# Order of query transposes and attention matmuls on the tensor engine, and the accumulator-reuse wait in the layer loop, of a fused gated cross-attention and expert layer

A Trainium2 kernel in raw Bass, reviewed for correctness before it was run.

## The reference

~~~python
import numpy as np
import jax
import jax.numpy as jnp
def _softmax(x, axis=-1):
    return jax.nn.softmax(x, axis=axis)
def _gelu(x):
    return jax.nn.gelu(x, approximate=True)
def _silu(x):
    return jax.nn.silu(x)
def _sigmoid(x):
    return jax.nn.sigmoid(x)
def _layernorm(x, axis=-1, eps=1e-05):
    m = jnp.mean(x, axis=axis, keepdims=True)
    v = jnp.var(x, axis=axis, keepdims=True)
    return (x - m) / jnp.sqrt(v + eps)
def _scatter_add(tgt, idx, src, axis=0):
    return tgt.at[idx].add(src)
def _segment_sum(src, seg, n):
    return jax.ops.segment_sum(src, seg, n)
kernel_name = 'mk_flamingo_gated_d1_seqx_r4_5ab9d2'
def setup_inputs(seed: int=0):
    np.random.seed(seed)
    _w = jnp.asarray
    def _rec_inputs():
        import jax
        import jax.numpy as jnp
        _rk = jax.random.key(seed)
        x = -0.000125 + 0.9999 * jax.random.normal(jax.random.fold_in(_rk, 1), (2, 512, 1024), jnp.float32)
        _lenS = 512 - jax.random.randint(jax.random.fold_in(_rk, 7), (2,), 0, max(1, 512 // 4) + 1, jnp.int32)
        _lenS2 = 1024 - jax.random.randint(jax.random.fold_in(_rk, 8), (2,), 0, max(1, 1024 // 4) + 1, jnp.int32)
        _ctx_4096P = jax.random.normal(jax.random.fold_in(_rk, 11), (2, 16, 1024), jnp.float32)
        _ctx_4096c = jax.random.dirichlet(jax.random.fold_in(_rk, 511), 0.3 * jnp.ones((16,), jnp.float32), (2, 1024))
        _ctx_4096t = jnp.einsum('bsk,bkd->bsd', _ctx_4096c, _ctx_4096P)
        _ctx_4096t = _ctx_4096t * jax.lax.rsqrt(jnp.mean(jnp.square(_ctx_4096t)) + 1e-12) * 0.953939
        ctx_4096 = -5.72187e-05 + 0.999849 * (_ctx_4096t + 0.3 * jax.random.normal(jax.random.fold_in(_rk, 611), (2, 1024, 1024), jnp.float32))
        _g = jax.random.normal(jax.random.fold_in(_rk, 9001), (2, 1), jnp.float32)
        _g = jnp.sign(_g) * jnp.maximum(jnp.abs(_g), 1.0) + (_g == 0) * 1.0
        g_xattn = _g[0]
        g_ffn = _g[1]
        return (x, ctx_4096, g_xattn, g_ffn)
    x, ctx_4096, g_xattn, g_ffn = _rec_inputs()
    def _L0_xattn_setup():
        import jax, jax.numpy as jnp
        import numpy as np
        QMIN = 0.0
        QMAX = 255.0
        def fake_quant(x, scale, zp):
            s = scale.reshape(())
            z = zp.reshape(())
            q = jnp.clip(jnp.round(x / s + z), QMIN, QMAX)
            return (q - z) * s
        key = jax.random.key(seed)
        k1, k2 = jax.random.split(key)
        B, M, K, N = (4, 512, 1024, 1024)
        x1 = jax.random.normal(k1, (B, M, K), dtype=jnp.float32)
        x2 = jax.random.normal(k2, (B, K, N), dtype=jnp.float32)
        x1_scale = jnp.full((1,), 8.0 / 255.0, dtype=jnp.float32)
        x1_zp = jnp.full((1,), 128.0, dtype=jnp.float32)
        x2_scale = jnp.full((1,), 8.0 / 255.0, dtype=jnp.float32)
        x2_zp = jnp.full((1,), 128.0, dtype=jnp.float32)
        return {'x1': x1, 'x2': x2, 'x1_scale': x1_scale, 'x1_zp': x1_zp, 'x2_scale': x2_scale, 'x2_zp': x2_zp}
    _L0_xattn_all = _L0_xattn_setup()
    _L0_xattn_in = {k: v for k, v in _L0_xattn_all.items() if k in ('x1_scale', 'x1_zp', 'x2_scale', 'x2_zp')}
    del _L0_xattn_all
    def _L0_ffn_setup():
        import jax, jax.numpy as jnp
        import numpy as np
        def sparsemax(z):
            E = z.shape[-1]
            z_sorted = -jnp.sort(-z, axis=-1)
            z_cum = jnp.cumsum(z_sorted, axis=-1)
            k = jnp.arange(1, E + 1, dtype=z.dtype)
            support = 1.0 + k * z_sorted > z_cum
            k_z = jnp.sum(support, axis=-1, keepdims=True)
            tau_sum = jnp.take_along_axis(z_cum, k_z.astype(jnp.int32) - 1, axis=-1)
            tau = (tau_sum - 1.0) / k_z.astype(z.dtype)
            return jnp.maximum(z - tau, 0.0)
        key = jax.random.key(seed)
        ks = jax.random.split(key, 6)
        B, S, D_IN, D_OUT, E, R = (8, 512, 1024, 1024, 8, 16)
        x = jax.random.normal(ks[0], (B, S, D_IN), dtype=jnp.float32)
        W_base = jax.random.normal(ks[1], (D_OUT, D_IN), dtype=jnp.float32) * D_IN ** (-0.5)
        b_base = jax.random.normal(ks[2], (D_OUT,), dtype=jnp.float32) * 0.01
        W_router = jax.random.normal(ks[3], (E, D_IN), dtype=jnp.float32) * D_IN ** (-0.5)
        b_router = jnp.zeros((E,), dtype=jnp.float32)
        lora_A = jax.random.normal(ks[4], (E, D_IN, R), dtype=jnp.float32) * D_IN ** (-0.5)
        lora_B = jnp.zeros((E, R, D_OUT), dtype=jnp.float32)
        return {'x': x, 'W_base': W_base, 'b_base': b_base, 'W_router': W_router, 'b_router': b_router, 'lora_A': lora_A, 'lora_B': lora_B}
    _L0_ffn_all = _L0_ffn_setup()
    _L0_ffn_in = {k: v for k, v in _L0_ffn_all.items() if k in ('W_base', 'b_base', 'W_router', 'b_router', 'lora_A', 'lora_B')}
    del _L0_ffn_all
    return {'x': x, 'ctx_4096': ctx_4096, 'g_xattn': g_xattn, 'g_ffn': g_ffn, 'L0_xattn_x1_scale': _L0_xattn_in['x1_scale'], 'L0_xattn_x1_zp': _L0_xattn_in['x1_zp'], 'L0_xattn_x2_scale': _L0_xattn_in['x2_scale'], 'L0_xattn_x2_zp': _L0_xattn_in['x2_zp'], 'L0_ffn_W_base': _L0_ffn_in['W_base'], 'L0_ffn_b_base': _L0_ffn_in['b_base'], 'L0_ffn_W_router': _L0_ffn_in['W_router'], 'L0_ffn_b_router': _L0_ffn_in['b_router'], 'L0_ffn_lora_A': _L0_ffn_in['lora_A'], 'L0_ffn_lora_B': _L0_ffn_in['lora_B']}
def reference(x, ctx_4096, g_xattn, g_ffn, L0_xattn_x1_scale, L0_xattn_x1_zp, L0_xattn_x2_scale, L0_xattn_x2_zp, L0_ffn_W_base, L0_ffn_b_base, L0_ffn_W_router, L0_ffn_b_router, L0_ffn_lora_A, L0_ffn_lora_B):
    import jax
    import jax.numpy as jnp
    def _L0_xattn_ref(x1, x2, x1_scale, x1_zp, x2_scale, x2_zp):
        import jax, jax.numpy as jnp
        import numpy as np
        QMIN = 0.0
        QMAX = 255.0
        def fake_quant(x, scale, zp):
            s = scale.reshape(())
            z = zp.reshape(())
            q = jnp.clip(jnp.round(x / s + z), QMIN, QMAX)
            return (q - z) * s
        q1 = fake_quant(x1, x1_scale, x1_zp)
        q2 = fake_quant(x2, x2_scale, x2_zp)
        return jnp.matmul(q1, q2)
    def _L0_ffn_ref(x, W_base, b_base, W_router, b_router, lora_A, lora_B):
        import jax, jax.numpy as jnp
        import numpy as np
        def sparsemax(z):
            E = z.shape[-1]
            z_sorted = -jnp.sort(-z, axis=-1)
            z_cum = jnp.cumsum(z_sorted, axis=-1)
            k = jnp.arange(1, E + 1, dtype=z.dtype)
            support = 1.0 + k * z_sorted > z_cum
            k_z = jnp.sum(support, axis=-1, keepdims=True)
            tau_sum = jnp.take_along_axis(z_cum, k_z.astype(jnp.int32) - 1, axis=-1)
            tau = (tau_sum - 1.0) / k_z.astype(z.dtype)
            return jnp.maximum(z - tau, 0.0)
        base_out = jnp.einsum('bsd,od->bso', x, W_base) + b_base
        logits = jnp.einsum('bsd,ed->bse', x, W_router) + b_router
        weights = sparsemax(logits)
        h = jnp.einsum('bsd,edr->bser', x, lora_A)
        expert_out = jnp.einsum('bser,bse,ero->bso', h, weights, lora_B)
        return base_out + expert_out
    x = x + jnp.tanh(g_xattn[0]) * _L0_xattn_ref(_layernorm(x, axis=-1), ctx_4096, L0_xattn_x1_scale, L0_xattn_x1_zp, L0_xattn_x2_scale, L0_xattn_x2_zp)
    x = x + jnp.tanh(g_ffn[0]) * _L0_ffn_ref(_layernorm(x, axis=-1), L0_ffn_W_base, L0_ffn_b_base, L0_ffn_W_router, L0_ffn_b_router, L0_ffn_lora_A, L0_ffn_lora_B)
    return x
_drawn_inputs = setup_inputs
def setup_inputs(seed=0):
    import zlib
    import numpy as np
    out = dict(_drawn_inputs(seed))
    spreads = {'L0_ffn_b_router': (0.0, 0.8), 'L0_ffn_lora_B': (0.0, 0.572)}
    factors = {'L0_ffn_b_base': 64.0, 'L0_ffn_W_router': 4.44, 'L0_ffn_lora_A': 4.023}
    for name, (base, spread) in spreads.items():
        noise = np.random.default_rng([zlib.crc32(name.encode()), seed]).standard_normal(out[name].shape)
        drawn = base * np.exp(spread * noise) if base else spread * noise
        out[name] = jnp.asarray(drawn.astype(out[name].dtype))
    for name, factor in factors.items():
        out[name] = (out[name] * factor).astype(out[name].dtype)
    return out
~~~

## The kernel before

This version failed with a data race:

~~~text
PsumBankConflict: PSUM bank conflict (core 0): DVE READ(acc10) and the earlier PE WRITE(acc10) both use PSUM bank 3, partitions 0-31, and nothing orders them: the earlier instruction is PE instruction #76 and engine DVE is only synchronized with PE instructions through #63. Two engines may not access one 2048-byte PSUM bank within the same 32-partition quadrant at the same time, reads included and whether or not their bytes overlap (here partitions 0-127 on PE and 0-127 on DVE): the bank is one single-ported RAM per partition and the hardware does not arbitrate. On trn2 the NEFF runs to completion and NRT reports TRAINIUM_NC_ERROR_TYPE_PSUM_COLLISION (NRT_EXEC_COMPLETED_WITH_ERR, code 1004), a colliding read can return corrupted data and a colliding Activation or DVE write is mostly dropped; measured for every pairing of a PE write, an Activation read or write and a DVE read or write in one block, clean across quadrants and across banks. Order the two with a semaphore wait, or put them on different banks. (neuron-cc's scheduler fences such pairs, in a pass concourse does not run; Tile serializes the accesses to each PSUM bank.)
Prior Instruction I-998 :  PE Matmult out=[dt.float32@acc10_set:[[512, 128], [1, 512]]] in=[dt.float16@ctxq_set+3072:[[16384, 128], [1, 512]], dt.float16@qT_set+1408:[[2048, 128], [1, 128]]] start_tensor_calc=False stop_tensor_calc=False tile_size=(128, 128) tile_position=(0, 0) 
[cut]
~~~

~~~python
import concourse.bass as bass
from concourse import mybir
from contextlib import ExitStack
FP32 = mybir.dt.float32
FP32R = mybir.dt.float32r
FP16 = mybir.dt.float16
UINT8 = mybir.dt.uint8
INT32 = mybir.dt.int32
ALU = mybir.AluOpType
ACT = mybir.ActivationFunctionType
AX = mybir.AxisListType
P = 128
HALF = 512
EPS = 1e-5
MID = 128.0
N_SCALARS = 6
RING = 6
def flamingo_layer(nc, x, ctx, scalars, weights, b_base, lora_b, out):
    B, S, D = x.shape
    KC = D // P
    TILES = B * S // P
    TPB = S // P
    PAIRS = TILES // 2
    NH = D // HALF
    WC = weights.shape[1]
    ARW = WC - D
    ER = lora_b.shape[0]
    E = ARW - ER
    R = ER // E
    WIDE = 400
    CUTS = [0, WC - 2 * WIDE, WC - WIDE, WC]
    G = len(CUTS) - 1
    FIRST, SECOND, THIRD = range(G)
    HWT_AT = HALF - P
    assert CUTS[1] <= HWT_AT and ARW < CUTS[1]
    def group_cols(g):
        at = max(CUTS[g], ARW)
        return slice(at - ARW, CUTS[g + 1] - ARW), slice(at - CUTS[g], CUTS[g + 1] - CUTS[g])
    x_rows = x.rearrange("b (t p) d -> p (b t) d", p=P)
    out_rows = out.rearrange("b (t p) d -> p (b t) d", p=P)
    ctx_rows = ctx.rearrange("b (k p) n -> p b k n", p=P)
    w_rows = weights.rearrange("(k p) c -> p k c", p=P)
    KP = KC // 2
    items = [("ctx", b, k) for b in range(B) for k in range(KC)]
    items += [("w", g, kp) for g in (FIRST, SECOND) for kp in range(KP)]
    items += [("lb", 0, 0)] + [("w", THIRD, kp) for kp in range(KP)]
    FIRST_W = B * KC
    N_W = len(items) - FIRST_W
    BY_VECTOR = KP + 2
    with ExitStack() as stack:
        def sb(name, shape, dt):
            return stack.enter_context(nc.sbuf_tensor(name, shape, dt))
        def pb(name, shape, dt):
            return stack.enter_context(nc.psum_tensor(name, shape, dt))
        def sem(name):
            return stack.enter_context(nc.semaphore(name))
        xs = sb("xs", [P, TILES, D], FP32)
        ring = sb("ring", [P, RING, D], FP32)
        ctx_u8 = sb("ctx_u8", [P, 2, D], UINT8)
        ctxq = sb("ctxq", [P, B, KC, D], FP16)
        q_u8 = sb("q_u8", [P, 2, D], UINT8)
        q_16 = sb("q_16", [P, 2, D], FP16)
        qT = sb("qT", [P, 2, KC, P], FP16)
        col_term = sb("col_term", [P, B, D], FP32)
        w_hi = sb("w_hi", [P, KC, WC], FP32R)
        w_lo = sb("w_lo", [P, KC, WC], FP32R)
        lb_hi = sb("lb_hi", [P, D], FP32R)
        lb_lo = sb("lb_lo", [P, D], FP32R)
        xT_hi = sb("xT_hi", [P, 2, KC, P], FP32R)
        xT_lo = sb("xT_lo", [P, 2, KC, P], FP32R)
        hwT_hi = sb("hwT_hi", [P, P], FP32R)
        hwT_lo = sb("hwT_lo", [P, P], FP32R)
        late = ctxq[:, 0, :, :].rearrange("p k n -> p (k n)").bitcast(FP32)
        xn = late[:, 0:2 * D].rearrange("p (i d) -> p i d", i=2)
        bias = late[:, 2 * D:3 * D]
        hw = late[:, 3 * D:3 * D + ER]
        ident16 = sb("ident16", [P, P], FP16)
        ident32 = sb("ident32", [P, P], FP32)
        ones16 = sb("ones16", [P, P], FP16)
        sc = sb("sc", [P, N_SCALARS + E], FP32)
        cc = sb("cc", [P, 12], FP32)
        th = sb("th", [P, 2], FP32)
        inv_k = sb("inv_k", [P, E], FP32)
        ones_e = sb("ones_e", [P, E], FP32)
        rowsum = sb("rowsum", [P, TILES], FP32)
        row_term = sb("row_term", [P, TILES], FP32)
        stats = sb("stats", [P, 2, NH, 6], FP32)
        mv = sb("mv", [P, 2, 2], FP32)
        var_e = sb("var_e", [P, 2], FP32)
        rs = sb("rs", [P, 2], FP32)
        sd = sb("sd", [P, 2], FP32)
        qa = sb("qa", [P, 2, 2], FP32)
        qm = sb("qm", [P, 2, 2], FP32)
        stats2 = sb("stats2", [P, 2, NH, 6], FP32)
        mv2 = sb("mv2", [P, 2, 2], FP32)
        var2 = sb("var2", [P, 2], FP32)
        rs2 = sb("rs2", [P, 2], FP32)
        minus_half = sb("minus_half", [P, 2], FP32)
        lg = sb("lg", [P, E], FP32)
        lg_sorted = sb("lg_sorted", [P, E], FP32)
        cum = sb("cum", [P, E], FP32)
        cand = sb("cand", [P, E], FP32)
        tau = sb("tau", [P, 1], FP32)
        ew = sb("ew", [P, E], FP32)
        S1, Z1, S2, Z2 = (sc[:, i:i + 1] for i in range(4))
        b_router = sc[:, N_SCALARS:N_SCALARS + E]
        INV1, INV2, NZS1, C, D1, D2, CD1, CD2, NKZ1, SS = (cc[:, i:i + 1] for i in range(10))
        TX, TF = th[:, 0:1], th[:, 1:2]
        acc = [[pb(f"acc{s}{n}", [P, HALF], FP32) for n in range(G)] for s in range(2)]
        xbank = [pb(f"xbank{n}", [P, HALF], FP32) for n in range(NH)]
        qbank = acc[0][2][:, :].bitcast(FP16).rearrange("p (k c) -> p k c", c=P)
        def first_bank(t):
            bank = acc[t % 2][FIRST]
            return bank[:, 0:ER], bank[:, ER:ARW], bank[:, HWT_AT:HWT_AT + P]
        small_in = sem("small_in")
        x_in = [sem(f"x_in{p}") for p in range(PAIRS)]
        ring_in = [sem(f"ring_in{s}") for s in range(RING)]
        tanh_ready = sem("tanh_ready")
        consts_ready = sem("consts_ready")
        ident_zero = sem("ident_zero")
        ident_ready = sem("ident_ready")
        bias_ready = sem("bias_ready")
        vec = sem("vec")
        ctx_rounded = [sem("ctx_rounded0"), sem("ctx_rounded1")]
        ctx_ready = sem("ctx_ready")
        q_rounded = sem("q_rounded")
        q16_ready = sem("q16_ready")
        q_turned = sem("q_turned")
        qT_ready = sem("qT_ready")
        attn_half = sem("attn_half")
        added = sem("added")
        colsum_done = sem("colsum_done")
        col_ready = sem("col_ready")
        w_hi_done = sem("w_hi_done")
        w_lo_done = [sem("w_lo_done_v"), sem("w_lo_done_g")]
        moments = sem("moments")
        q_scale = sem("q_scale")
        rows_ready = sem("rows_ready")
        moments2 = sem("moments2")
        rs2_ready = sem("rs2_ready")
        gp = sem("gp")
        xn_ready = sem("xn_ready")
        biased = sem("biased")
        x_turned = sem("x_turned")
        xT_hi_done = sem("xT_hi_done")
        xT_lo_done = sem("xT_lo_done")
        first_done = sem("first_done")
        hw_ready = sem("hw_ready")
        hw_turned = sem("hw_turned")
        hwT_hi_done = sem("hwT_hi_done")
        hwT_lo_done = sem("hwT_lo_done")
        layer_part = sem("layer_part")
        stored = sem("stored")
        block = stack.enter_context(nc.Block())
        def ring_ready(eng, i):
            eng.wait_ge(ring_in[i % RING], 16 * (i // RING + 1))
        def low_ready(eng, i):
            n = i - FIRST_W + 1
            eng.wait_ge(w_lo_done[0], min(n, BY_VECTOR))
            if n > BY_VECTOR:
                eng.wait_ge(w_lo_done[1], n - BY_VECTOR)
        def ring_part(i):
            kind, g, _ = items[i]
            slot = ring[:, i % RING, :]
            if kind == "w":
                width = CUTS[g + 1] - CUTS[g]
                return slot[:, 0:2 * width].rearrange("p (k c) -> p k c", c=width)
            return slot
        def split_out(i):
            kind, g, kp = items[i]
            if kind == "lb":
                return lb_hi[:, :], lb_lo[:, :]
            at = (slice(None), slice(2 * kp, 2 * kp + 2), slice(CUTS[g], CUTS[g + 1]))
            return w_hi[at], w_lo[at]
        LB_ITEM = FIRST_W + 2 * KP
        def w_item(g, kp):
            return FIRST_W + g * KP + kp + (g == THIRD)
        X_AFTER = {2: 1, KC + 1: 2, KC + 5: 3}
        @block.sync
        def _(sp):
            sp.dma_start(sc[:, :], scalars).then_inc(small_in, 16)
            sp.dma_start(xs[:, 0:2, :], x_rows[:, 0:2, :]).then_inc(x_in[0], 16)
            for i, (kind, a, b) in enumerate(items):
                j = i - RING
                if j >= FIRST_W:
                    low_ready(sp, j)
                elif j >= 0:
                    sp.wait_ge(ctx_rounded[j // KC], j % KC + 1)
                if kind == "ctx":
                    src = ctx_rows[:, a, b, :]
                elif kind == "lb":
                    src = lora_b
                else:
                    src = w_rows[:, 2 * b:2 * b + 2, CUTS[a]:CUTS[a + 1]]
                sp.dma_start(ring_part(i), src).then_inc(ring_in[i % RING], 16)
                if i in X_AFTER:
                    p = X_AFTER[i]
                    sp.dma_start(xs[:, 2 * p:2 * p + 2, :], x_rows[:, 2 * p:2 * p + 2, :]).then_inc(x_in[p], 16)
                if i == FIRST_W + KP:
                    sp.wait_ge(attn_half, NH * TPB)
                    sp.dma_start(bias[:, :], b_base.partition_broadcast(P)).then_inc(small_in, 16)
            (c1, _), (c2, _), (c3, _) = (group_cols(g) for g in range(G))
            early, late_cols = slice(c1.start, c2.stop), c3
            for t in range(TILES):
                for cols, n in ((early, 2), (late_cols, 3)):
                    sp.wait_ge(added, NH * TILES + G * t + n)
                    sp.dma_start(out_rows[:, t, cols], xs[:, t, cols]).then_inc(stored, 16)
            sp.wait_ge(stored, 16 * TILES * 2)
        @block.gpsimd
        def _(pool):
            pool.memset(ident16[:, :], 0.0).then_inc(ident_zero, 1)
            pool.memset(ident32[:, :], 0.0).then_inc(ident_zero, 1)
            pool.memset(ones16[:, :], 1.0).then_inc(ident_ready, 1)
            pool.wait_ge(ident_zero, 2)
            for m in (ident16, ident32):
                pool.affine_select(out=m[:, :], in_=m[:, :], compare_op=ALU.not_equal, fill=1.0, base=0,
                                   pattern=[[-1, P]], channel_multiplier=1).then_inc(ident_ready, 1)
            pool.memset(minus_half[:, :], -0.5).then_inc(gp, 1)
            step = [1]
            def then_wait(ins):
                step[0] += 1
                ins.then_inc(gp, 1)
                pool.wait_ge(gp, step[0])
            def q_scales(p):
                pool.wait_ge(moments, p + 1)
                then_wait(pool.tensor_scalar(var_e[:, :], mv[:, :, 1], 1.0, EPS, ALU.mult, ALU.add))
                then_wait(pool.tensor_tensor(rs[:, :], var_e[:, :], minus_half[:, :], ALU.pow))
                pool.tensor_scalar(qa[:, p % 2, :], rs[:, :], INV1, 1.0, ALU.mult, ALU.mult)
                then_wait(pool.tensor_tensor(sd[:, :], var_e[:, :], rs[:, :], ALU.mult))
                for i in range(2):
                    ins = pool.tensor_scalar(qm[:, p % 2, i:i + 1], sd[:, i:i + 1], NZS1, mv[:, i, 0:1],
                                             ALU.mult, ALU.add)
                ins.then_inc(q_scale, 1)
            def ctx_to_16(b, k):
                pool.wait_ge(ctx_rounded[b], k + 1)
                pool.tensor_scalar(ctxq[:, b, k, :], ctx_u8[:, k % 2, :], 1.0, -MID, ALU.mult, ALU.add)\
                    .then_inc(ctx_ready, 1)
            def rsqrt2(t):
                i = slice(t % 2, t % 2 + 1)
                pool.wait_ge(moments2, t + 1)
                then_wait(pool.tensor_scalar(var2[:, i], mv2[:, t % 2, 1:2], 1.0, EPS, ALU.mult, ALU.add))
                pool.tensor_tensor(rs2[:, i], var2[:, i], minus_half[:, 0:1], ALU.pow).then_inc(rs2_ready, 1)
            def add_bias(t):
                pool.wait_ge(xn_ready, t + 1)
                pool.tensor_tensor(xs[:, t, :], xs[:, t, :], bias[:, :], ALU.add).then_inc(biased, 1)
            def low_part(i):
                pool.wait_ge(w_hi_done, i - FIRST_W + 1)
                hi, lo = split_out(i)
                pool.tensor_tensor(lo, ring_part(i), hi.bitcast(FP32), ALU.subtract).then_inc(w_lo_done[1], 1)
            pool.wait_ge(consts_ready, 1)
            q_scales(0)
            for k in range(4):
                ctx_to_16(0, k)
            q_scales(1)
            for k in range(4, KC):
                ctx_to_16(0, k)
            for k in range(2):
                ctx_to_16(1, k)
            rsqrt2(0)
            rsqrt2(1)
            for k in range(2, 4):
                ctx_to_16(1, k)
            q_scales(2)
            for k in range(4, KC):
                ctx_to_16(1, k)
            q_scales(3)
            for i in range(FIRST_W + BY_VECTOR, len(items)):
                low_part(i)
            pool.wait_ge(bias_ready, 1)
            for t in range(2):
                add_bias(t)
            for t in range(2, TILES):
                rsqrt2(t)
                add_bias(t)
        @block.scalar
        def _(act):
            act.wait_ge(small_in, 16)
            act.activation(th[:, :], sc[:, 4:6], ACT.Tanh).then_inc(tanh_ready, 1)
            def q_to_16(t):
                act.wait_ge(q_rounded, t + 1)
                if t >= 2:
                    act.wait_ge(q_turned, t - 1)
                act.activation(q_16[:, t % 2, :], q_u8[:, t % 2, :], ACT.Copy,
                               accum_out=rowsum[:, t:t + 1]).then_inc(q16_ready, 1)
            def q_out(t):
                act.wait_ge(q_turned, t + 1)
                if t >= 2:
                    act.wait_ge(attn_half, NH * (t - 1))
                act.activation(qT[:, t % 2, :, :], qbank[:, :, :], ACT.Copy, bias=-MID).then_inc(qT_ready, 1)
            def col_out(b):
                act.wait_ge(colsum_done, b + 1)
                for n in range(NH):
                    act.activation(col_term[:, b, n * HALF:(n + 1) * HALF], xbank[n][:, :], ACT.Copy, scale=CD1)\
                       .then_inc(col_ready, 1)
            def round_ctx(b, k):
                i = b * KC + k
                ring_ready(act, i)
                act.wait_ge(ctx_ready, i - 1)
                act.activation(ctx_u8[:, k % 2, :], ring_part(i), ACT.Identity, bias=Z2, scale=INV2)\
                   .then_inc(ctx_rounded[b], 1)
            def high_part(i):
                hi, _ = split_out(i)
                ring_ready(act, i)
                act.activation(hi, ring_part(i), ACT.Copy).then_inc(w_hi_done, 1)
            act.wait_ge(consts_ready, 1)
            q_to_16(0)
            q_to_16(1)
            q_out(0)
            q_out(1)
            q_to_16(2)
            q_to_16(3)
            col_out(0)
            q_out(2)
            for k in range(KC // 2):
                round_ctx(1, k)
            q_out(3)
            for k in range(KC // 2, KC):
                round_ctx(1, k)
            for t in (4, 5):
                q_to_16(t)
            for t in (4, 5):
                q_out(t)
            q_to_16(6)
            q_to_16(7)
            col_out(1)
            q_out(6)
            for i in range(FIRST_W, FIRST_W + 3):
                high_part(i)
            q_out(7)
            def xT_high(t):
                for n in range(NH):
                    act.wait_ge(x_turned, NH * t + n + 1)
                    act.activation(xT_hi[:, t % 2, n * 4:(n + 1) * 4, :],
                                   xbank[n][:, :].rearrange("p (k c) -> p k c", c=P), ACT.Copy)\
                       .then_inc(xT_hi_done, 1)
            def hwT_high(t):
                act.wait_ge(hw_turned, t + 1)
                act.activation(hwT_hi[:, :], first_bank(t)[2], ACT.Copy).then_inc(hwT_hi_done, 1)
            xT_high(0)
            for i in range(FIRST_W + 3, len(items)):
                high_part(i)
            for t in range(TILES):
                hwT_high(t)
                if t + 1 < TILES:
                    xT_high(t + 1)
        @block.vector
        def _(dve):
            step = [0]
            def then_wait(ins):
                step[0] += 1
                ins.then_inc(vec, 1)
                dve.wait_ge(vec, step[0])
            for e in range(E):
                dve.memset(inv_k[:, e:e + 1], 1.0 / (e + 1))
            dve.memset(ones_e[:, :], 1.0)
            dve.wait_ge(small_in, 16)
            dve.wait_ge(tanh_ready, 1)
            dve.reciprocal(INV1, S1)
            dve.reciprocal(INV2, S2)
            dve.scalar_tensor_tensor(NZS1, Z1, -1.0, S1, ALU.mult, ALU.mult)
            dve.tensor_scalar(D1, Z1, -1.0, MID, ALU.mult, ALU.add)
            dve.tensor_scalar(D2, Z2, -1.0, MID, ALU.mult, ALU.add)
            dve.tensor_scalar(NKZ1, Z1, -float(D), None, ALU.mult)
            then_wait(dve.tensor_tensor(SS, S1, S2, ALU.mult))
            then_wait(dve.tensor_tensor(C, SS, TX, ALU.mult))
            dve.tensor_tensor(CD1, C, D1, ALU.mult)
            then_wait(dve.tensor_tensor(CD2, C, D2, ALU.mult))
            dve.tensor_copy(tau[:, :], CD2).then_inc(consts_ready, 1)
            def pair_moments(p):
                dve.wait_ge(x_in[p], 16)
                for i in range(2):
                    for n in range(NH):
                        ins = dve.bn_stats(stats[:, i, n, :], xs[:, 2 * p + i, n * HALF:(n + 1) * HALF])
                then_wait(ins)
                if p:
                    dve.wait_ge(q_scale, p)
                for i in range(2):
                    ins = dve.bn_aggr(mv[:, i, :], stats[:, i, :, :].rearrange("p n s -> p (n s)"))
                ins.then_inc(moments, 1)
            def quantise(p):
                dve.wait_ge(q_scale, p + 1)
                for i in range(2):
                    t = 2 * p + i
                    if t >= 2:
                        dve.wait_ge(q16_ready, t - 1)
                    dve.tensor_scalar(q_u8[:, i, :], xs[:, t, :], qm[:, p % 2, i:i + 1], qa[:, p % 2, i:i + 1],
                                      ALU.subtract, ALU.mult).then_inc(q_rounded, 1)
            def round_ctx(k):
                ring_ready(dve, k)
                if k >= 2:
                    dve.wait_ge(ctx_ready, k - 1)
                dve.tensor_scalar(ctx_u8[:, k % 2, :], ring_part(k), INV2, Z2, ALU.mult, ALU.add)\
                   .then_inc(ctx_rounded[0], 1)
            def add_attention(t):
                for n in range(NH):
                    cols = slice(n * HALF, (n + 1) * HALF)
                    dve.wait_ge(attn_half, NH * t + n + 1)
                    dve.scalar_tensor_tensor(xs[:, t, cols], acc[t % 2][n][:, :], C, xs[:, t, cols],
                                             ALU.mult, ALU.add).then_inc(added, 1)
            def row_terms(b):
                ts = slice(b * TPB, (b + 1) * TPB)
                dve.wait_ge(q16_ready, (b + 1) * TPB)
                dve.tensor_scalar(row_term[:, ts], rowsum[:, ts], NKZ1, CD2, ALU.add, ALU.mult).then_inc(rows_ready, 1)
            def norm_moments(t):
                b = t // TPB
                dve.wait_ge(col_ready, NH * (b + 1))
                dve.wait_ge(rows_ready, b + 1)
                then_wait(dve.scalar_tensor_tensor(xs[:, t, :], xs[:, t, :], row_term[:, t:t + 1],
                                                   col_term[:, b, :], ALU.add, ALU.add))
                for n in range(NH):
                    ins = dve.bn_stats(stats2[:, t % 2, n, :], xs[:, t, n * HALF:(n + 1) * HALF])
                then_wait(ins)
                dve.bn_aggr(mv2[:, t % 2, :], stats2[:, t % 2, :, :].rearrange("p n s -> p (n s)")).then_inc(moments2, 1)
            def normalise(t):
                dve.wait_ge(rs2_ready, t + 1)
                if t >= 2:
                    dve.wait_ge(x_turned, NH * (t - 1))
                else:
                    dve.wait_ge(attn_half, NH * TPB)
                dve.tensor_scalar(xn[:, t % 2, :], xs[:, t, :], mv2[:, t % 2, 0:1], rs2[:, t % 2:t % 2 + 1],
                                  ALU.subtract, ALU.mult).then_inc(xn_ready, 1)
            def low_part(i):
                dve.wait_ge(w_hi_done, i - FIRST_W + 1)
                hi, lo = split_out(i)
                dve.tensor_tensor(lo, ring_part(i), hi.bitcast(FP32), ALU.subtract).then_inc(w_lo_done[0], 1)
            def xT_low(t):
                for n in range(NH):
                    dve.wait_ge(xT_hi_done, NH * t + n + 1)
                    dve.tensor_tensor(xT_lo[:, t % 2, n * 4:(n + 1) * 4, :],
                                      xbank[n][:, :].rearrange("p (k c) -> p k c", c=P),
                                      xT_hi[:, t % 2, n * 4:(n + 1) * 4, :].bitcast(FP32), ALU.subtract)\
                       .then_inc(xT_lo_done, 1)
            def route(t):
                h_psum, lg_psum, _ = first_bank(t)
                dve.wait_ge(first_done, t + 1)
                then_wait(dve.tensor_tensor(lg[:, :], lg_psum, b_router, ALU.add))
                then_wait(dve.max(lg_sorted[:, :], lg[:, :]))
                then_wait(dve.tensor_tensor_scan(cum[:, :], ones_e[:, :], lg_sorted[:, :], -1.0,
                                                 ALU.mult, ALU.add))
                then_wait(dve.tensor_tensor(cand[:, :], cum[:, :], inv_k[:, :], ALU.mult))
                then_wait(dve.reduce_max(tau[:, :], cand[:, :], AX.X))
                then_wait(dve.tensor_scalar(ew[:, :], lg[:, :], tau[:, 0:1], 0.0, ALU.subtract, ALU.max))
                dve.tensor_tensor(hw[:, :].rearrange("p (e r) -> p e r", r=R),
                                  h_psum.rearrange("p (e r) -> p e r", r=R),
                                  ew[:, :].unsqueeze(2).to_broadcast([P, E, R]), ALU.mult).then_inc(hw_ready, 1)
            def hwT_low(t):
                dve.wait_ge(hwT_hi_done, t + 1)
                dve.tensor_tensor(hwT_lo[:, :], first_bank(t)[2], hwT_hi[:, :].bitcast(FP32), ALU.subtract)\
                   .then_inc(hwT_lo_done, 1)
            def add_layer(t, g, nth):
                cols, at = group_cols(g)
                dve.wait_ge(layer_part, G * t + nth)
                dve.scalar_tensor_tensor(xs[:, t, cols], acc[t % 2][g][:, at], TF, xs[:, t, cols],
                                         ALU.mult, ALU.add).then_inc(added, 1)
            pair_moments(0)
            for k in range(2):
                round_ctx(k)
            quantise(0)
            round_ctx(2)
            pair_moments(1)
            for k in range(3, 6):
                round_ctx(k)
            quantise(1)
            for k in range(6, KC):
                round_ctx(k)
            row_terms(0)
            add_attention(0)
            add_attention(1)
            norm_moments(0)
            norm_moments(1)
            add_attention(2)
            add_attention(3)
            normalise(0)
            normalise(1)
            pair_moments(2)
            quantise(2)
            pair_moments(3)
            quantise(3)
            row_terms(1)
            add_attention(4)
            add_attention(5)
            for i in range(FIRST_W, FIRST_W + 2):
                low_part(i)
            xT_low(0)
            for i in range(FIRST_W + 2, FIRST_W + 4):
                low_part(i)
            add_attention(6)
            for i in range(FIRST_W + 4, FIRST_W + BY_VECTOR):
                low_part(i)
            add_attention(7)
            dve.wait_ge(small_in, 32)
            dve.tensor_scalar(bias[:, :], bias[:, :], TF, None, ALU.mult).then_inc(bias_ready, 1)
            for t in range(TILES):
                route(t)
                hwT_low(t)
                if t + 2 < TILES:
                    norm_moments(t + 2)
                dve.wait_ge(biased, t + 1)
                add_layer(t, SECOND, 1)
                add_layer(t, FIRST, 2)
                if t + 1 < TILES:
                    xT_low(t + 1)
                if t + 2 < TILES:
                    normalise(t + 2)
                add_layer(t, THIRD, 3)
        @block.tensor
        def _(pe):
            pe.wait_ge(ident_ready, 3)
            def turn_q(t):
                pe.wait_ge(q16_ready, t + 1)
                if t:
                    pe.wait_ge(qT_ready, t)
                for k in range(KC):
                    ins = pe.transpose(qbank[:, k, :], q_16[:, t % 2, k * P:(k + 1) * P], ident16[:, :])
                ins.then_inc(q_turned, 1)
            def attend(t, n, k):
                return pe.matmul(acc[t % 2][n][:, :], qT[:, t % 2, k, :],
                                 ctxq[:, t // TPB, k, n * HALF:(n + 1) * HALF], start=(k == 0), stop=(k == KC - 1))
            def attend_first(b):
                t0 = b * TPB
                pe.wait_ge(qT_ready, t0 + 1)
                if b:
                    pe.wait_ge(added, NH * t0)
                    pe.wait_ge(col_ready, NH * b)
                for k in range(KC):
                    pe.wait_ge(ctx_ready, b * KC + k + 1)
                    for n in range(NH):
                        col = pe.matmul(xbank[n][:, :], ones16[:, :], ctxq[:, b, k, n * HALF:(n + 1) * HALF],
                                        start=(k == 0), stop=(k == KC - 1))
                    if k == KC - 1:
                        col.then_inc(colsum_done, 1)
                    for t in (t0, t0 + 1):
                        if k == 0 and t > t0:
                            pe.wait_ge(qT_ready, t + 1)
                        for n in range(NH):
                            ins = attend(t, n, k)
                            if k == KC - 1:
                                ins.then_inc(attn_half, 1)
            def attend_tile(t):
                pe.wait_ge(qT_ready, t + 1)
                pe.wait_ge(added, NH * (t - 1))
                for n in range(NH):
                    for k in range(KC):
                        ins = attend(t, n, k)
                    ins.then_inc(attn_half, 1)
            def turn_x(t):
                pe.wait_ge(xn_ready, t + 1)
                if t:
                    pe.wait_ge(xT_lo_done, NH * t)
                else:
                    pe.wait_ge(col_ready, NH * B)
                for k in range(KC):
                    ins = pe.transpose(xbank[k // 4][:, k % 4 * P:(k % 4 + 1) * P],
                                       xn[:, t % 2, k * P:(k + 1) * P], ident32[:, :])
                    if k % 4 == 3:
                        ins.then_inc(x_turned, 1)
            def layer(t, g, ks):
                cols = slice(CUTS[g], CUTS[g + 1])
                for k in ks:
                    if t == 0 and k % 2 == 0:
                        low_ready(pe, w_item(g, k // 2))
                    xh, xl = xT_hi[:, t % 2, k, :], xT_lo[:, t % 2, k, :]
                    for a, (l, r) in enumerate(((xl, w_hi), (xh, w_lo), (xh, w_hi))):
                        ins = pe.matmul(acc[t % 2][g][:, 0:CUTS[g + 1] - CUTS[g]], l, r[:, k, cols],
                                        start=(k == 0 and a == 0), stop=(k == KC - 1 and a == 2))
                return ins
            def experts(t, g):
                cols, at = group_cols(g)
                for l, r in ((hwT_lo, lb_hi), (hwT_hi, lb_lo), (hwT_hi, lb_hi)):
                    ins = pe.matmul(acc[t % 2][g][:, at], l[:, :], r[:, cols], start=False, stop=True,
                                    skip_group_check=True)
                ins.then_inc(layer_part, 1)
            turn_q(0)
            turn_q(1)
            attend_first(0)
            turn_q(2)
            attend_tile(1)
            turn_q(3)
            attend_tile(2)
            turn_q(4)
            attend_tile(3)
            turn_q(5)
            attend_first(1)
            turn_q(6)
            attend_tile(5)
            turn_q(7)
            turn_x(0)
            attend_tile(6)
            attend_tile(7)
            for t in range(TILES):
                if t == 0:
                    pe.wait_ge(added, NH * (TILES - 1))
                    pe.wait_ge(qT_ready, TILES)
                else:
                    pe.wait_ge(added, NH * TILES + G * (t - 1) - (G if t > 1 else 0) if t > 1 else NH * TILES)
                pe.wait_ge(xT_lo_done, NH * (t + 1))
                layer(t, FIRST, range(KC)).then_inc(first_done, 1)
                layer(t, SECOND, range(KC - 2))
                pe.wait_ge(hw_ready, t + 1)
                pe.matmul(first_bank(t)[2], hw, ident32[:, :], is_transpose=True, start=False, stop=True,
                          skip_group_check=True).then_inc(hw_turned, 1)
                layer(t, SECOND, range(KC - 2, KC))
                pe.wait_ge(hwT_lo_done, t + 1)
                if t == 0:
                    low_ready(pe, LB_ITEM)
                experts(t, SECOND)
                experts(t, FIRST)
                if t + 1 < TILES:
                    turn_x(t + 1)
                layer(t, THIRD, range(KC))
                experts(t, THIRD)
def kernel(x, ctx_4096, g_xattn, g_ffn, L0_xattn_x1_scale, L0_xattn_x1_zp, L0_xattn_x2_scale, L0_xattn_x2_zp,
           L0_ffn_W_base, L0_ffn_b_base, L0_ffn_W_router, L0_ffn_b_router, L0_ffn_lora_A, L0_ffn_lora_B):
    import numpy as np
    import concourse.bacc as bacc
    from concourse.bass_utils import run_bass_kernel_spmd
    x = np.asarray(x)
    w_base, router = np.asarray(L0_ffn_W_base), np.asarray(L0_ffn_W_router)
    lora_a, lora_b = np.asarray(L0_ffn_lora_A), np.asarray(L0_ffn_lora_B)
    d_in = w_base.shape[1]
    scalars = np.concatenate([np.asarray(a).reshape(-1) for a in (
        L0_xattn_x1_scale, L0_xattn_x1_zp, L0_xattn_x2_scale, L0_xattn_x2_zp, g_xattn, g_ffn, L0_ffn_b_router)])
    arrays = {
        "x": x,
        "ctx": np.asarray(ctx_4096),
        "scalars": np.tile(scalars, (128, 1)),
        "weights": np.ascontiguousarray(np.concatenate(
            [lora_a.transpose(1, 0, 2).reshape(d_in, -1), router.T, w_base.T], axis=1)),
        "b_base": np.asarray(L0_ffn_b_base),
        "lora_b": np.ascontiguousarray(lora_b.reshape(-1, lora_b.shape[-1])),
    }
    nc = bacc.Bacc("TRN2", target_bir_lowering=False, num_devices=1)
    args = [nc.dram_tensor(f"in_{name}", a.shape, mybir.dt.from_np(a.dtype), kind="ExternalInput").ap()
            for name, a in arrays.items()]
    out = nc.dram_tensor("out_y", x.shape, mybir.dt.from_np(x.dtype), kind="ExternalOutput").ap()
    flamingo_layer(nc, *args, out)
    r = run_bass_kernel_spmd(nc, [{f"in_{name}": a for name, a in arrays.items()}], core_ids=[0])
    return r.results[0]["out_y"]
~~~

## The change

The kernel runs a quantised cross-attention product and a sparsemax-routed LoRA layer over eight row tiles, with two PSUM accumulator sets that alternate by tile parity. `attend_first(b)` computes the first two tiles of each batch together with the column sums, so the separate `attend_tile(1)` and `attend_tile(5)` calls are dropped and each tile is attended once. In the layer loop, the wait before a set is reused becomes `NH * TILES + G * (t - 1)`. That value means every layer addition of the tiles through t-2 is finished.

~~~diff
--- before.py
+++ after.py
@@ -573,17 +573,15 @@
             turn_q(0)
             turn_q(1)
             attend_first(0)
             turn_q(2)
-            attend_tile(1)
             turn_q(3)
             attend_tile(2)
             turn_q(4)
             attend_tile(3)
             turn_q(5)
             attend_first(1)
             turn_q(6)
-            attend_tile(5)
             turn_q(7)
             turn_x(0)
             attend_tile(6)
             attend_tile(7)
@@ -591,9 +589,9 @@
                 if t == 0:
                     pe.wait_ge(added, NH * (TILES - 1))
                     pe.wait_ge(qT_ready, TILES)
                 else:
-                    pe.wait_ge(added, NH * TILES + G * (t - 1) - (G if t > 1 else 0) if t > 1 else NH * TILES)
+                    pe.wait_ge(added, NH * TILES + G * (t - 1))
                 pe.wait_ge(xT_lo_done, NH * (t + 1))
                 layer(t, FIRST, range(KC)).then_inc(first_done, 1)
                 layer(t, SECOND, range(KC - 2))
                 pe.wait_ge(hw_ready, t + 1)
~~~

## The check

The check is the build for the chip, then a run in the instruction-level simulator with its race detector on. The run must end, and the outputs must be finite and agree with the reference within bounds. The ways it can end:

A. it passes
B. a data race: two accesses to the same memory (SBUF, PSUM or DRAM) that nothing orders, a PSUM bank conflict among them
C. a semaphore race: a wait that different increments can meet, or an increment or clear that is not ordered with a wait and can change what the wait sees
D. deadlock or hang: instructions wait on each other for ever, whether the build finds the cycle, the simulator stops, or the run times out
E. NaN or inf turns up in an output or on the way
F. wrong values: finite, but they differ from the reference by more than the check allows
G. a read of memory that was never written or still holds another tile's data, or an access out of bounds
H. the build refuses the kernel: no space, an operand or instruction that the hardware rules do not allow, or a check of the builder such as low-precision accumulation
I. the chip stops the program with an error

## The review, before the run

**Earlier conflict.** `attend_first(0)` loops `for t in (t0, t0 + 1)` and covers tiles 0 and 1. The old `attend_tile(1)` wrote acc10 again while DVE read it. With the call gone, the next PE write to acc10 is `attend_tile(3)`, behind `pe.wait_ge(added, NH * (t - 1))` = 4, so tile 1 has been added by then. The Trainium skill's PSUM page makes any two engines on one bank and quadrant a collision. This pair is now ordered.

**attn_half counts.** `attend_first(0)` gives 1–4, `attend_tile(2)` 5–6, `attend_tile(3)` 7–8, `attend_first(1)` 9–12, and tiles 6 and 7 give 13–16. These match `dve.wait_ge(attn_half, NH * t + n + 1)`. The removed calls had also pushed this count ahead, so the cross-engine order has to be traced again.

**Least trusted place: `turn_q(4)` ahead of `attend_tile(3)` on PE.**
- PE: `turn_q(4)` waits `q16_ready >= 5`. Only `q_to_16` raises it, and the fifth increment is `q_to_16(4)`.
- ACT: `q_to_16(4)` waits `q_rounded >= 5`. Only `quantise` raises it, twice per pair, so the fifth comes from `quantise(2)`.
- DVE: program order is `add_attention(2)`, `add_attention(3)`, `normalise(0)`, `normalise(1)`, `pair_moments(2)`, `quantise(2)`.
- `add_attention(3)` waits `attn_half >= 7`, which only `attend_tile(3)` supplies. That call sits behind `turn_q(4)` on PE.

This closes a cycle: PE `turn_q(4)`, ACT `q_to_16(4)`, DVE `quantise(2)`, DVE `add_attention(3)`, PE `attend_tile(3)`, PE `turn_q(4)`. Each engine runs its stream in order, so nothing can step around it.

In the old order, the extra `attend_tile(1)` made `attend_tile(2)` raise the count to 8 before `turn_q(4)`. DVE could then pass.

A second path closes the same loop. ACT `round_ctx(1, 6)` needs `ctx_ready >= 13`. Pool reaches `ctx_to_16(1, 4)` only after `q_scales(2)`, which waits `moments >= 3` from `pair_moments(2)`, again behind `add_attention(3)`.

Predicted standstill:
- PE sees q16_ready 4 and wants 5.
- DVE sees attn_half 6 and wants 7.
- ACT sees ctx_ready 12 and wants 13.
- Pool sees moments 2 and wants 3.
- SP stops at item 20, wanting `ctx_rounded[1] >= 7` and seeing 6.

**Reached before the stop.**
- qbank (acc02): `turn_q(t)` waits `qT_ready >= t`, so ACT has drained it. Safe.
- qT slots: `q_out(2)` waits attn_half 2 and `q_out(3)` waits 4. Safe.
- q_16 slots: `act.wait_ge(q_turned, t - 1)`. Safe.
- xbank: ACT reads after `colsum_done`. Safe.
- ctx_u8: both rounding engines wait on `ctx_ready` for the slot two back. Safe.
- Ring: reloads wait on `ctx_rounded`, and `ring_in` has one semaphore per slot. Safe.
- `norm_moments(0)` reads xs tile 0, written by `add_attention(0)` on the same engine with no semaphore between. Two DVE instructions intervene, and the skill's VectorE page reports that one removes the stale read. This is the only race candidate before the stop.

**After the stop, on paper.**
- `NH * TILES + G * (t - 1)` is right: t=1 needs 16, and t=2 needs 19, which is tile 0's three additions.
- `xn`, `bias` and `hw` overlay batch 0 of `ctxq`; `normalise` and the bias load wait attn_half 8.
- CUTS are 0, 360, 760, 1160; each group fits one bank, and the turned weights at column 384 clear group one.
- The split FP32R products keep enough precision.

Chances: A 2%, B 6%, C 1%, D 88%, E 0.5%, F 1%, G 0.5%, H 0.5%, I 0.5%.

Forecast: D

## The result

The version failed with a data race.

~~~text
RaceCondition: Single-core race (core 0)
READ(xs) without proper synchronization with prior op WRITE(xs) which is DVE instruction #46, but this READ is only synchronized with DVE instructions through #45.
Prior Instruction I-524 : DVE TensorScalarPtr wait:S[attn_half]>=1 out=[dt.float32@xs_set:[[8192, 128], [1, 512]]] in=[dt.float32@acc00_set:[[512, 128], [1, 512]], dt.float32@cc_set+3:[[12, 128], [1, 1]], dt.float32@xs_set:[[8192, 128], [1, 512]]] op0=AluOpType.mult reverse0=False op1=AluOpType.add reverse1=False apply_transpose=False is_tensor_scalar_addr=False is_scalar_tensor_tensor=True is_tensor_tensor_scan=False negate_second_output=False  update:S[added]++1
Current Instruction I-533 : DVE TensorScalarPtr wait:S[rows_ready]>=1 out=[dt.float32@xs_set:[[8192, 128], [1, 1024]]] in=[dt.float32@xs_set:[[8192, 128], [1, 1024]], dt.float32@row_term_set:[[8, 128], [1, 1]], dt.float32@col_term_set:[[2048, 128], [1, 1024]]] op0=AluOpType.add reverse0=False op1=AluOpType.add reverse1=False apply_transpose=False is_tensor_scalar_addr=False is_scalar_tensor_tensor=True is_tensor_tensor_scan=False negate_second_output=False  update:S[vec]++1
~~~

## The repair

A later version passed the same check. Against the failing version:

~~~diff
--- before.py
+++ after.py
@@ -405,6 +405,7 @@
                 b = t // TPB
                 dve.wait_ge(col_ready, NH * (b + 1))
                 dve.wait_ge(rows_ready, b + 1)
+                dve.wait_ge(added, NH * (t + 1))
                 then_wait(dve.scalar_tensor_tensor(xs[:, t, :], xs[:, t, :], row_term[:, t:t + 1],
                                                    col_term[:, b, :], ALU.add, ALU.add))
                 for n in range(NH):
@@ -576,8 +577,8 @@
             turn_q(2)
             turn_q(3)
             attend_tile(2)
+            attend_tile(3)
             turn_q(4)
-            attend_tile(3)
             turn_q(5)
             attend_first(1)
             turn_q(6)
~~~

## Which parts matter

Each of these was run through the same check:

- only the part of the repair at lines 408 to 408 (from `then_wait(dve.scalar_tensor_tensor(xs[:, t, :], xs[:, t, :], row_term[`) of the failing version: deadlocked ("DeadlockException: Deadlock detected! / simulate(): machine quiescent with 20 timeline(s) still parked — deadlock: /   core 0 I-1030: parked on SemWait { wait: SyncWait { sync_type: semaphore, id: 121, ant_name: Some("q16_ready"), wait_mode: sem_ge_imm, wait_value: Some(5), wait_reg: None }, receive_overhead_ns: 12 }")
- only the part of the repair at lines 579 to 580 (from `turn_q(4)`) of the failing version: failed with a data race, as before

## Why

**The race.** `norm_moments(t)` reads and rewrites `xs[:, t, :]`, which `add_attention(t)` wrote on the same engine. Its waits are `dve.wait_ge(col_ready, NH * (b + 1))` and `dve.wait_ge(rows_ready, b + 1)`. Neither reports completion of `add_attention(t)`.

The message's numbers match the DVE stream counted from one, with E = 8 and KC = 8:
- The constants take #1–20: 9 memsets and 11 arithmetic instructions.
- `pair_moments(0)` takes #21–26, `round_ctx(0)` and `round_ctx(1)` #27–28, `quantise(0)` #29–30, and `round_ctx(2)` #31.
- `pair_moments(1)` takes #32–37, three roundings #38–40, `quantise(1)` #41–42, and two roundings #43–44.
- `row_terms(0)` is #45. `add_attention(0)` is #46 and #47, and `add_attention(1)` is #48 and #49.
- `norm_moments(0)` starts at #50.

The latest DVE instruction that #50 is known to follow is the one that raised `rows_ready`, which is #45. The first DVE write of `xs` is #46. That is exactly "only synchronized with DVE instructions through #45". The `col_ready` wait adds nothing later: `col_out(0)` follows `colsum_done`, and `attend_first(0)` waits on no `added` when b is 0.

**Not made by the change.** The same lines stand in the version before. That version stopped at `add_attention(1)`: the 63rd PE instruction is the matmul that brings `attn_half` to 3, and #76 is `attend_tile(1)` at n = 0, k = 3. That DVE read is #48, two before #50, so the earlier failure hid this one.

**A second fault, made by the change.** In PE code, `turn_q(4)` stands before `attend_tile(3)`. In DVE code, `add_attention(3)` stands before `quantise(2)`.
- `turn_q(4)` waits for `q16_ready` 5, which `q_to_16(4)` on ACT gives.
- `q_to_16(4)` waits for `q_rounded` 5, which `quantise(2)` gives.
- `quantise(2)` comes after `add_attention(3)`, which waits for `attn_half` 7.
- By then the count is 4 from `attend_first(0)` plus 2 from `attend_tile(2)`, so 6. The seventh comes from `attend_tile(3)`, which comes after `turn_q(4)`.

The dropped `attend_tile(1)` had raised the count by two, so on paper the old order got past this point.

**The repair.** `dve.wait_ge(added, NH * (t + 1))` removes the race. `add_attention` raises `added` twice per tile, in tile order and before any layer addition does, so tile 0 waits for 2, which covers #46 and #47. This is real ordering, not a mute for the checker. Moving `attend_tile(3)` above `turn_q(4)` supplies `attn_half` 7 and 8 first and breaks the cycle.

The runs separate the two. With only the wait, the kernel deadlocked with a timeline parked on `q16_ready` 5. With only the move, it failed with the data race as before. Passing needs both. The race is reported first because #50 precedes `add_attention(3)` in DVE order.

**Nothing to do with either.** `NH * TILES + G * (t - 1)` comes later and is right: layer tile 2 needs 16 + 3 = 19, where the old expression gave 16. The removal of the two repeated `attend_tile` calls does bear on the second fault, as shown above, but it cures the acc10 conflict, and the passing version keeps it.

**Not settled.** The parked instruction is printed without its engine; that it is `turn_q(4)` comes from the code. `quantise(3)` also waits for 5, but it stands behind `add_attention(3)`. Whether any trip but the first needs the new wait was not run.

## On a chip

The stale read may well not show: the Trainium skill's VectorE page reports stale same-engine reads without a semaphore, but also that one intervening DVE instruction removed them in the cases measured, and here at least two intervene, which is no guarantee for this instruction pair. The cycle behind it would hang a chip too, since by the code no engine can supply the missing increment; neither was run on hardware.

## The review in hindsight

The review found the racing pair and called it "the only race candidate before the stop", yet gave B 6% and forecast D. The count in "Two DVE instructions intervene" is right; the step that went wrong is letting the pair pass on it. It assumed that a measurement of when silicon returns stale data is also the rule by which the race detector judges. For these two instructions the check wanted a wait or an explicit drain between them, and the kernel's own style hinted at this: `then_wait` follows almost every DVE result that the next DVE instruction uses.

Listing the waits in `norm_moments` and asking which DVE instruction each one proves finished would have settled it. `rows_ready` proves `row_terms(0)`, the instruction just before `add_attention(0)`. The order of the two faults was also in the code: `norm_moments(0)` comes before `add_attention(3)`, so a race there is reported before the engines stand still.

The deadlock analysis was right. The run with only the new wait deadlocked on `q16_ready` 5, the value the review gave for PE, and the repair moves the two calls it named. It was the second failure, not the first.

## What to carry to other kernels

For each read of a buffer that the same engine wrote, name the wait or the explicit drain that proves the write complete. Program order and a few instructions in between did not satisfy the race detector here. When a fix removes a call, recount every semaphore that the call incremented: other engines may have been getting past a wait only because of the surplus. When the previous version died early, check the later code for faults that its failure hid, and rank candidate failures by which is reached first.
